# Attention finish: combining the two softmaxes in a side-split layout moved by DMA before the block transpose, with the Pool, DVE and SP schedules rearranged to match

A Trainium2 kernel in raw Bass, reviewed for correctness before it was run.

## The reference

~~~python
import numpy as np
import jax
import jax.numpy as jnp
def _softmax(x, axis=-1):
    return jax.nn.softmax(x, axis=axis)
def _gelu(x):
    return jax.nn.gelu(x, approximate=True)
def _silu(x):
    return jax.nn.silu(x)
def _sigmoid(x):
    return jax.nn.sigmoid(x)
def _layernorm(x, axis=-1, eps=1e-05):
    m = jnp.mean(x, axis=axis, keepdims=True)
    v = jnp.var(x, axis=axis, keepdims=True)
    return (x - m) / jnp.sqrt(v + eps)
def _scatter_add(tgt, idx, src, axis=0):
    return tgt.at[idx].add(src)
def _segment_sum(src, seg, n):
    return jax.ops.segment_sum(src, seg, n)
kernel_name = 'mk_sandwich_d1_jaxref_r4_3a0c24'
def setup_inputs(seed: int=0):
    np.random.seed(seed)
    _w = jnp.asarray
    def _L0_attn_setup():
        import jax, jax.numpy as jnp
        import numpy as np
        import math
        EMBED_DIM = 256
        NUM_HEADS = 16
        NUM_KV_HEADS = 16
        DEPTH = 12
        HEAD_DIM = EMBED_DIM // NUM_HEADS // 2
        LAMBDA_INIT = 0.8 - 0.6 * math.exp(-0.3 * DEPTH)
        EPS = 1e-05
        THETA = 0.0001
        def rope(q):
            b, s, h, d = q.shape
            pos = jnp.arange(s, dtype=jnp.float32)[:, None]
            freq = 1.0 / THETA ** (2.0 * jnp.arange(d // 2, dtype=jnp.float32) / d)
            ang = pos * freq
            cos = jnp.cos(ang)[None, :, None, :].astype(q.dtype)
            sin = jnp.sin(ang)[None, :, None, :].astype(q.dtype)
            qr = q.reshape(b, s, h, d // 2, 2)
            q0, q1 = (qr[..., 0], qr[..., 1])
            out = jnp.stack([q0 * cos - q1 * sin, q0 * sin + q1 * cos], axis=-1)
            return out.reshape(q.shape)
        key = jax.random.key(seed)
        ks = jax.random.split(key, 10)
        d = EMBED_DIM
        sd = 1.0 / math.sqrt(d)
        return {'x': jax.random.normal(ks[0], (1, 512, d), dtype=jnp.float32), 'Wq': jax.random.normal(ks[1], (d, d), dtype=jnp.float32) * sd, 'Wk': jax.random.normal(ks[2], (d, d), dtype=jnp.float32) * sd, 'Wv': jax.random.normal(ks[3], (d, d), dtype=jnp.float32) * sd, 'Wo': jax.random.normal(ks[4], (d, d), dtype=jnp.float32) * sd, 'lambda_q1': jax.random.normal(ks[5], (HEAD_DIM,), dtype=jnp.float32) * 0.1, 'lambda_k1': jax.random.normal(ks[6], (HEAD_DIM,), dtype=jnp.float32) * 0.1, 'lambda_q2': jax.random.normal(ks[7], (HEAD_DIM,), dtype=jnp.float32) * 0.1, 'lambda_k2': jax.random.normal(ks[8], (HEAD_DIM,), dtype=jnp.float32) * 0.1, 'subln_g': jnp.ones((2 * HEAD_DIM,), dtype=jnp.float32)}
    _L0_attn_in = _L0_attn_setup()
    def _L0_ffn_setup():
        import jax, jax.numpy as jnp
        import numpy as np
        B, S, D, E, H, K = (64, 512, 256, 32, 1024, 8)
        key = jax.random.key(seed)
        k0, k1, k2, k3 = jax.random.split(key, 4)
        x = jax.random.normal(k0, (B, S, D), jnp.float32)
        gate_w = jax.random.normal(k1, (E, D), jnp.float32) * (1.0 / np.sqrt(D))
        gate_b = jnp.zeros((E,), jnp.float32)
        w1 = jax.random.normal(k2, (E, D + 1, H), jnp.float32) * (1.0 / np.sqrt(D + 1))
        w2 = jax.random.normal(k3, (E, H + 1, D), jnp.float32) * (1.0 / np.sqrt(H + 1))
        return {'x': x, 'gate_w': gate_w, 'gate_b': gate_b, 'w1': w1, 'w2': w2}
    _L0_ffn_in = _L0_ffn_setup()
    _d = {'L0_attn_x': _L0_attn_in['x'], 'L0_attn_Wq': _L0_attn_in['Wq'], 'L0_attn_Wk': _L0_attn_in['Wk'], 'L0_attn_Wv': _L0_attn_in['Wv'], 'L0_attn_Wo': _L0_attn_in['Wo'], 'L0_attn_lambda_q1': _L0_attn_in['lambda_q1'], 'L0_attn_lambda_k1': _L0_attn_in['lambda_k1'], 'L0_attn_lambda_q2': _L0_attn_in['lambda_q2'], 'L0_attn_lambda_k2': _L0_attn_in['lambda_k2'], 'L0_attn_subln_g': _L0_attn_in['subln_g'], 'L0_ffn_gate_w': _L0_ffn_in['gate_w'], 'L0_ffn_gate_b': _L0_ffn_in['gate_b'], 'L0_ffn_w1': _L0_ffn_in['w1'], 'L0_ffn_w2': _L0_ffn_in['w2']}
    _x0 = _d['L0_attn_x']
    _d['L0_attn_x'] = jax.random.normal(jax.random.fold_in(jax.random.key(seed), 1), (16, 1024, 256), dtype=_x0.dtype)
    del _x0
    return _d
def reference(L0_attn_x, L0_attn_Wq, L0_attn_Wk, L0_attn_Wv, L0_attn_Wo, L0_attn_lambda_q1, L0_attn_lambda_k1, L0_attn_lambda_q2, L0_attn_lambda_k2, L0_attn_subln_g, L0_ffn_gate_w, L0_ffn_gate_b, L0_ffn_w1, L0_ffn_w2):
    def _L0_attn_ref(x, Wq, Wk, Wv, Wo, lambda_q1, lambda_k1, lambda_q2, lambda_k2, subln_g):
        import jax, jax.numpy as jnp
        import numpy as np
        import math
        EMBED_DIM = 256
        NUM_HEADS = 16
        NUM_KV_HEADS = 16
        DEPTH = 12
        HEAD_DIM = EMBED_DIM // NUM_HEADS // 2
        LAMBDA_INIT = 0.8 - 0.6 * math.exp(-0.3 * DEPTH)
        EPS = 1e-05
        THETA = 0.0001
        def rope(q):
            b, s, h, d = q.shape
            pos = jnp.arange(s, dtype=jnp.float32)[:, None]
            freq = 1.0 / THETA ** (2.0 * jnp.arange(d // 2, dtype=jnp.float32) / d)
            ang = pos * freq
            cos = jnp.cos(ang)[None, :, None, :].astype(q.dtype)
            sin = jnp.sin(ang)[None, :, None, :].astype(q.dtype)
            qr = q.reshape(b, s, h, d // 2, 2)
            q0, q1 = (qr[..., 0], qr[..., 1])
            out = jnp.stack([q0 * cos - q1 * sin, q0 * sin + q1 * cos], axis=-1)
            return out.reshape(q.shape)
        b, s, d = x.shape
        H, hd = (NUM_HEADS, HEAD_DIM)
        scaling = hd ** (-0.5)
        q = (x @ Wq).reshape(b, s, 2 * H, hd)
        k = (x @ Wk).reshape(b, s, 2 * NUM_KV_HEADS, hd)
        v = (x @ Wv).reshape(b, s, NUM_KV_HEADS, 2 * hd)
        q = rope(q).transpose(0, 2, 1, 3) * scaling
        k = rope(k).transpose(0, 2, 1, 3)
        v = v.transpose(0, 2, 1, 3)
        scores = jnp.einsum('bhqd,bhkd->bhqk', q, k)
        probs = jax.nn.softmax(scores.astype(jnp.float32), axis=-1).astype(scores.dtype)
        lam1 = jnp.exp(jnp.sum(lambda_q1 * lambda_k1))
        lam2 = jnp.exp(jnp.sum(lambda_q2 * lambda_k2))
        lam = (lam1 - lam2 + LAMBDA_INIT).astype(q.dtype)
        probs = probs.reshape(b, H, 2, s, s)
        w = probs[:, :, 0] - lam * probs[:, :, 1]
        attn = jnp.einsum('bhqk,bhkd->bhqd', w, v)
        rms = jax.lax.rsqrt(jnp.mean(attn * attn, axis=-1, keepdims=True) + EPS)
        attn = attn * rms * subln_g
        attn = attn * (1.0 - LAMBDA_INIT)
        attn = attn.transpose(0, 2, 1, 3).reshape(b, s, H * 2 * hd)
        return attn @ Wo
    def _L0_ffn_ref(x, gate_w, gate_b, w1, w2):
        import jax, jax.numpy as jnp
        import numpy as np
        B, S, D, E, H, K = (64, 512, 256, 32, 1024, 8)
        b, s, d = x.shape
        logits = jnp.einsum('bsd,ed->bse', x, gate_w) + gate_b
        probs = jax.nn.softmax(logits, axis=-2)
        vals_t, idx_t = jax.lax.top_k(probs.transpose(0, 2, 1), K)
        vals = vals_t.transpose(0, 2, 1)
        idx = idx_t.transpose(0, 2, 1)
        flat_idx = idx.reshape(b, K * E)
        tok = jnp.take_along_axis(x, flat_idx[:, :, None], axis=1)
        tok = tok.reshape(b, K, E, d)
        merged = jnp.einsum('bked,bke->bed', tok, vals)
        ones = jnp.ones(merged.shape[:-1] + (1,), merged.dtype)
        h = jnp.einsum('bei,eih->beh', jnp.concatenate([merged, ones], -1), w1)
        h = jax.nn.gelu(h, approximate=False)
        o = jnp.einsum('bej,ejo->beo', jnp.concatenate([h, ones], -1), w2)
        out_tok = jnp.einsum('beo,bke->bkeo', o, vals).reshape(b, K * E, d)
        out = jnp.zeros_like(x).at[jnp.arange(b)[:, None], flat_idx].add(out_tok)
        return out
    x = L0_attn_x
    x = x + _layernorm(_L0_attn_ref(_layernorm(x, axis=-1), L0_attn_Wq, L0_attn_Wk, L0_attn_Wv, L0_attn_Wo, L0_attn_lambda_q1, L0_attn_lambda_k1, L0_attn_lambda_q2, L0_attn_lambda_k2, L0_attn_subln_g), axis=-1)
    x = x + _layernorm(_L0_ffn_ref(_layernorm(x, axis=-1), L0_ffn_gate_w, L0_ffn_gate_b, L0_ffn_w1, L0_ffn_w2), axis=-1)
    return x
_drawn_inputs = setup_inputs
def setup_inputs(seed=0):
    import zlib
    import numpy as np
    out = dict(_drawn_inputs(seed))
    spreads = {'L0_attn_subln_g': (1.0, 0.2), 'L0_ffn_gate_b': (0.0, 2.0)}
    factors = {'L0_attn_lambda_q1': 5.168,
     'L0_attn_lambda_k1': 3.094,
     'L0_attn_lambda_q2': 3.675,
     'L0_attn_lambda_k2': 3.321}
    for name, (base, spread) in spreads.items():
        noise = np.random.default_rng([zlib.crc32(name.encode()), seed]).standard_normal(out[name].shape)
        drawn = base * np.exp(spread * noise) if base else spread * noise
        out[name] = jnp.asarray(drawn.astype(out[name].dtype))
    for name, factor in factors.items():
        out[name] = (out[name] * factor).astype(out[name].dtype)
    return out
~~~

## The kernel before

This version passed the check below.

Parts that the change does not touch are left out, as marked.

~~~python
import math
from contextlib import ExitStack
import numpy as np
import concourse.bass as bass
from concourse import mybir
F32 = mybir.dt.float32
BF16 = mybir.dt.bfloat16
ALU = mybir.AluOpType
ACT = mybir.ActivationFunctionType
AX = mybir.AxisListType
P = 128
S, D = 1024, 256
HEADS, HD = 16, 8
QKH = 2 * HEADS
VD = 2 * HD
EXPERTS, HIDDEN, TOPK = 32, 1024, 8
TILES = S // P
KC = D // P
HALF = S // 2
PARTS = 3
PAIR = 2
STACK_BUFS = 4
QUAD = 4
PRODUCTS = 6 * HD
SCORE_ROW, TRY_ROW = 0, 64
LAMBDA_INIT = 0.8 - 0.6 * math.exp(-0.3 * 12)
SCALE = HD ** -0.5
EPS = 1e-5
THETA = 0.0001
HALF_HD = HD // 2
def stack_loads(queue, q_scr, k_scr, first_head, q_stack, k_stack, loaded):
    heads_q = q_scr[bass.ds(first_head, QUAD)].rearrange("h r d s -> (r d) h s")
    heads_k = k_scr[bass.ds(first_head, QUAD)].rearrange("h r d s -> (r d) h s")
    for first_row in (SCORE_ROW, TRY_ROW):
        row = first_row
        for parts in (3, 2, 1):
            rows = parts * HD
            queue.dma_start(q_stack[row:row + rows].rearrange("r pair c s -> r (pair c) s"),
                            heads_q[0:rows]).then_inc(loaded, 16)
            row += rows
        row = first_row
# ... lines 42 to 46 left out
STACK_DMAS = 2 * (3 + 6)
FIRST_STACKS = 2
FIRST_TRIES = 2 * TILES
# ... lines 50 to 52 left out
class Build:
    def __init__(self, nc, io, batches, ctx):
        self.nc, self.io, self.B = nc, io, batches
        def shared(name, shape):
            return ctx.enter_context(nc.sbuf_tensor(name, shape, F32))
# ... lines 58 to 63 left out
        def scratch(name, shape, dtype):
            return nc.dram_tensor(name, shape, dtype).ap()
# ... lines 66 to 74 left out
    def project(self):
        nc, io, B = self.nc, self.io, self.B
        CHUNKS = 2 * KC
        RING = CHUNKS
        pairs = B // 2
        with ExitStack() as ctx:
            def sb(name, shape, dt=F32):
                return ctx.enter_context(nc.sbuf_tensor("pr_" + name, shape, dt))
            def sem(name):
                return ctx.enter_context(nc.semaphore("pr_" + name))
# ... lines 85 to 99 left out
            ps_t = ctx.enter_context(nc.psum_tensor("pr_ps_t", [P, 2, HALF], F32))
            ps_q = ctx.enter_context(nc.psum_tensor("pr_ps_q", [P, 2, S], F32))
            ps_v = ctx.enter_context(nc.psum_tensor("pr_ps_v", [P, 2, 2 * D], F32))
# ... lines 103 to 116 left out
            CONSTS, LATER = 6, 6 + PAIR + P // VD
# ... lines 118 to 132 left out
            def _(sp):
# ... lines 134 to 141 left out
                for h in range(P // VD):
                    sp.dma_start(self.gain[h * VD:(h + 1) * VD], io["subln_g"].rearrange("(d o) -> d o", o=1)).then_inc(
                        later_loaded, 16)
                sp.dma_start(self.gate_w[:], io["gate_wt"].rearrange("(k p) e -> p k e", p=P)).then_inc(later_loaded, 16)
# ... lines 146 to 153 left out
                sp.dma_start(self.k_stack[row:row + PARTS].rearrange("r u pair c s -> r (u pair c) s"),
                             ones[:].unsqueeze(1).to_broadcast([PARTS, QUAD * STACK_BUFS, S])).then_inc(later_loaded, 16)
                def load(n, u):
                    sp.wait_ge(xn_ready, 2 * (n - 1))
                    sp.dma_start(x_in[:, u], x[bass.ds(n, 1)].rearrange("o p t d -> (o p) t d")).then_inc(x_loaded[u], 16)
                def batch(n, u, more):
                    if more:
                        load(n + 3, 1 - u)
                    for ch in range(CHUNKS):
# ... lines 163 to 166 left out
                        for r in range(PARTS):
                            sp.dma_start(dst[:, r, side], parts[:, ch, r, :]).then_inc(parts_stored[ch], 16)
                        if ch == 1:
                            sp.wait_ge(v_copied, CHUNKS * (n + 1) + 2)
# ... lines 171 to 191 left out
            def _(pool):
# ... lines 193 to 197 left out
                def scale(m):
# ... lines 199 to 203 left out
                    pool.wait_ge(pool_step, m + 1)
                    nc.gpsimd.tensor_tensor(bias[:], neg_mean[:], rstd[:], ALU.mult).then_inc(rstd_done, 1)
                def add(c, ch):
                    pool.wait_ge(products_done, c + 2 - ch % 2 + 2)
                    out = rotated[:, ch // 2, ch % 2]
                    nc.gpsimd.tensor_tensor(out, out, from_odd[:, ch % 2], ALU.add if ch % 2 else ALU.subtract).then_inc(
                        add_done, 1)
                def third_part(c, ch):
# ... lines 212 to 232 left out
            def _(act):
# ... lines 234 to 237 left out
                for j in range(RING):
                    act.sem_inc(parts_stored[j], 16 * PARTS)
                def normalise(m, u, side):
                    act.wait_ge(rstd_done, m + 1)
                    if not (isinstance(m, int) and m == 0):
                        act.wait_ge(t_done, KC * (2 * m - 1 + side))
                    for t in range(side * TILES // 2, (side + 1) * TILES // 2):
                        last = nc.scalar.activation(xn[:, t], x_in[:, u, t], ACT.Identity, bias=bias[:, t:t + 1],
# ... lines 246 to 288 left out
            def _(dve):
# ... lines 290 to 292 left out
                def statistics(m, i, u):
# ... lines 294 to 307 left out
                    nc.vector.tensor_scalar(neg_mean[:], mean_var[:, :, 0], -1.0, None, ALU.mult)
                    nc.vector.tensor_scalar(var[:], mean_var[:, :, 1], EPS, None, ALU.add).then_inc(var_done, 1)
                def leave_out(c, ch):
                    dve.wait_ge(part1_done, c + 1)
# ... lines 312 to 314 left out
                def slot(n, i, u, ch, has, more, more2):
# ... lines 316 to 324 left out
                    if ch % 2 == 0 and has(4):
                        dve.wait_ge(rest_done, c - 2 + 2)
                    nc.vector.tensor_tensor(second, ps_q[:, ch % 2], (cos if ch % 2 else sin)[:], ALU.mult).then_inc(
                        products_done, 1)
                    if has(2):
# ... lines 330 to 401 left out
    def hold_for_route(self, tiles, semaphores):
        nc = self.nc
        def sb(name, shape):
            return tiles.enter_context(nc.sbuf_tensor("ro_" + name, shape, F32))
        def sem(name):
            return semaphores.enter_context(nc.semaphore("ro_" + name))
# ... lines 408 to 425 left out
    def output_weights(self, dve):
        self.nc.vector.tensor_scalar(self.wo[:].rearrange("p k n -> p (k n)"), self.wo_in[:].rearrange("p k n -> p (k n)"),
                                     self.gain[:], math.sqrt(VD) * (1.0 - LAMBDA_INIT), ALU.mult, ALU.mult).then_inc(
            self.wo_done, 1)
    def attend(self, block, semaphores):
        nc, io, B = self.nc, self.io, self.B
        quads = B * QKH // QUAD
        BUFS = STACK_BUFS
        AHEAD = 1
        GROUPS = 2 * TILES
        LAG = 2
        HEAD = 14
        HALVES = 2 * 2 * GROUPS
        SLOTS = 3
        E_BUFS = 16
        E_GROUPS = E_BUFS // QUAD
        TRIES = QUAD * TILES
        SIDE = TRIES // 2
        BLK = 32
        BLOCKS = HALF // BLK
        loops = quads // BUFS - 1
        PE_HEAD, ACT_HEAD, DVE_HEAD = 200, 144, 192
        with ExitStack() as ctx:
            def sb(name, shape, dt=F32):
                return ctx.enter_context(nc.sbuf_tensor("at_" + name, shape, dt))
            def sem(name):
                return semaphores.enter_context(nc.semaphore("at_" + name))
            q_stack, k_stack = self.q_stack, self.k_stack
            v = sb("v", [P, BUFS, 2, 3 * VD * TILES])
            e = sb("e", [P, E_BUFS, HALF])
            largest, largest_t = self.largest, sb("largest_t", [P, BLK])
            zeros, negated, rest = sb("zeros", [P, BLK]), sb("negated", [P, BLK]), sb("rest", [P, BLK])
            parts = sb("parts", [P, PARTS, BLK], BF16)
            sums, totals = sb("sums", [P, 2, HALF]), sb("totals", [P, 2, BLK])
            crossed, crossed_t = sb("crossed", [P, HALF + BLK]), sb("crossed_t", [P, HALF + BLK])
            second, both = sb("second", [P, BLOCKS, VD]), sb("both", [P, BLOCKS])
            attn_t = sb("attn_t", [P, BLOCKS // 2, 2, VD])
            attn, square = sb("attn", [P, BLOCKS, VD]), sb("square", [P, BLOCKS, VD])
            mean_eps, rms = sb("mean_eps", [P, BLOCKS]), sb("rms", [P, BLOCKS])
            sixteen_eps, minus_half = sb("sixteen_eps", [P, BLOCKS]), sb("minus_half", [P, BLOCKS])
            out = sb("out", [P, 2, HALF // 2])
            lam_in, lam_prod = sb("lam_in", [P, 4, HD]), sb("lam_prod", [P, 2, HD])
            lam_dot, lam_exp, neg_lam = sb("lam_dot", [P, 2]), sb("lam_exp", [P, 2]), sb("neg_lam", [P, 1])
            ps_e = ctx.enter_context(nc.psum_tensor("at_ps_e", [P, SLOTS, HALF], F32))
            ps_m = ctx.enter_context(nc.psum_tensor("at_ps_m", [P, 2, S], F32))
            ps_o = ctx.enter_context(nc.psum_tensor("at_ps_o", [P, HALF], F32))
            lam_loaded, lam_dots, lam_exps = sem("lam_loaded"), sem("lam_dots"), sem("lam_exps")
            lam_done, lam_step, ones_set = sem("lam_done"), sem("lam_step"), sem("ones_set")
            stacks_loaded = [sem(f"stacks_loaded{u}") for u in range(BUFS)]
            rows_loaded = [[sem(f"rows_loaded{c}{u}") for u in range(BUFS)] for c in range(2)]
            v_loaded = [sem(f"v_loaded{u}") for u in range(BUFS)]
            scores_done, exp_done, sums_done, sums_read = (sem("scores_done"), sem("exp_done"), sem("sums_done"),
                                                           sem("sums_read"))
            tries_done, max_done, max_turned, split_done = (sem("tries_done"), sem("max_done"), sem("max_turned"),
                                                            sem("split_done"))
            max_stored, attn_done, out_done = sem("max_stored"), sem("attn_done"), sem("out_done")
            out_stored, pool_step = [sem("out_stored0"), sem("out_stored1")], sem("pool_step")
            ONES = 6
            SPLIT_STEPS, FINISH_STEPS = 4, 11
            DVE_HEAD_PERIODS, TURN_SUMS, TURN_OUT = 12, 5, 11
            COPY_AT = QUAD * LAG - 1
            TOTAL_DMAS = 2 * QUAD
            passed = sem("passed")
            crossed_done, totals_moved, sums_turned = sem("crossed_done"), sem("totals_moved"), sem("sums_turned")
            def bank(u, j):
                at = HALVES * u + j
                return {BUFS * HALVES - 2: 0, BUFS * HALVES - 1: 2}.get(at, at % SLOTS)
            def scores_since(u, j):
                return {0: 2, 1: 4, BUFS * HALVES - 2: 2, BUFS * HALVES - 1: 4}.get(HALVES * u + j, SLOTS)
            @block.sync
            def _(sp):
                for j, name in enumerate(("lambda_q1", "lambda_k1", "lambda_q2", "lambda_k2")):
                    sp.dma_start(lam_in[:, j], io[name].unsqueeze(0).to_broadcast([P, HD])).then_inc(lam_loaded, 16)
                def load_stacks(n, u):
                    stack_loads(sp, self.q_scr, self.k_scr, QUAD * n, q_stack[:, u], k_stack[:, u], stacks_loaded[u])
                def load_rows(n, u, c):
                    sp.wait_ge(split_done, 2 * n + c + 1)
                    maxima = self.max_scr[bass.ds(2 * n + c, 1)]
                    by_block = maxima.rearrange("o r pair (t g q) -> g (o pair t) r q", t=TILES, q=BLK)
                    for g in range(P // BLK):
                        sp.dma_start(by_block[g], parts[BLK * g:BLK * g + SIDE]).then_inc(max_stored, 16)
                    sp.wait_ge(max_stored, 16 * (P // BLK) * (2 * n + c + 1))
                    row = SCORE_ROW + PRODUCTS
                    sp.dma_start(q_stack[row:row + PARTS, u, :, c], maxima.rearrange("o r pair s -> (o r) pair s")).then_inc(
                        rows_loaded[c][u], 16)
                def load_v(n, u):
                    sp.dma_start(v[:, u, :, VD * TILES:2 * VD * TILES],
                                 self.v_scr[bass.ds(2 * n, 2)].rearrange("h p m -> p h m")).then_inc(v_loaded[u], 16)
                def move_totals(n, c):
                    sp.wait_ge(sums_read, 2 * n + c + 1 + 1)
                    sp.sem_inc(passed, 1)
                    sp.wait_ge(crossed_done, 2 * n + 2)
                    for g in range(QUAD):
                        row = 32 * g + (0 if c else VD)
                        sp.dma_start(totals[32 * g:32 * g + BLOCKS, c], sums[row:row + 1, c]).then_inc(totals_moved, 16)
                def store(n, u):
                    sp.wait_ge(out_done, n + 1)
                    for g in range(QUAD):
                        rows = self.attn_scr[bass.ds(2 * VD * n + VD * (g // 2), VD)]
                        columns = rows[:, (g % 2) * HALF:(g % 2 + 1) * HALF]
                        sp.dma_start(columns.rearrange("v (s c) -> s v c", s=2),
                                     out[32 * g:32 * g + 32, u % 2]).then_inc(out_stored[u % 2], 16)
                def first_half(n, u, more):
                    move_totals(n, 0)
                    if more:
                        load_rows(n + AHEAD, (u + AHEAD) % BUFS, 0)
                        load_v(n + AHEAD, (u + AHEAD) % BUFS)
                def second_half(n, u, more, load):
                    move_totals(n, 1)
                    if more:
                        load_rows(n + AHEAD, (u + AHEAD) % BUFS, 1)
                    if load:
                        sp.wait_ge(scores_done, HALVES * (n + 1))
                        load_stacks(n + BUFS, u)
                sp.wait_ge(ones_set, ONES)
                for u in range(AHEAD):
                    load_v(u, u)
                    for c in range(2):
                        load_rows(u, u, c)
                for u in range(FIRST_STACKS, BUFS):
                    load_stacks(u, u)
                first_half(0, 0, True)
# ... lines 548 to 553 left out
                for u in range(BUFS):
                    n = BUFS * loops + u
                    if u == BUFS - 1:
                        for half in range(2):
                            sp.wait_ge(out_stored[half], 16 * QUAD * (1 + QKH // QUAD))
                        self.first_tokens(sp)
                    second_half(n, u, u < BUFS - AHEAD, False)
# ... lines 561 to 563 left out
                for u in range(2):
                    sp.wait_ge(out_stored[u], 16 * QUAD * (1 + quads // 2))
            @block.gpsimd
            def _(pool):
                nc.gpsimd.memset(v[:, :, :, 0:VD * TILES], 1.0).then_inc(ones_set, 1)
                nc.gpsimd.memset(v[:, :, :, 2 * VD * TILES:], 1.0).then_inc(ones_set, 1)
                nc.gpsimd.memset(totals[:], 1.0).then_inc(ones_set, 1)
                pool.sem_inc(crossed_done, 2)
                nc.gpsimd.memset(zeros[:], 0.0).then_inc(ones_set, 1)
                nc.gpsimd.memset(sixteen_eps[:], VD * EPS).then_inc(ones_set, 1)
                nc.gpsimd.memset(minus_half[:], -0.5).then_inc(ones_set, 1)
                pool.wait_ge(ones_set, ONES)
                def split(h, base):
                    pool.wait_ge(max_turned, h + 1)
                    nc.gpsimd.tensor_tensor(negated[:], zeros[:], largest_t[:], ALU.subtract).then_inc(pool_step, 1)
                    if not (isinstance(h, int) and h == 0):
                        pool.wait_ge(max_stored, 16 * (P // BLK) * h)
                    nc.gpsimd.tensor_tensor(parts[:, 0], zeros[:], largest_t[:], ALU.subtract).then_inc(pool_step, 1)
                    pool.wait_ge(pool_step, base + 2)
                    nc.gpsimd.tensor_tensor(rest[:], negated[:], parts[:, 0], ALU.subtract).then_inc(pool_step, 1)
                    pool.wait_ge(pool_step, base + 3)
                    nc.gpsimd.tensor_tensor(parts[:, 1], rest[:], zeros[:], ALU.add).then_inc(pool_step, 1)
                    pool.wait_ge(pool_step, base + 4)
                    nc.gpsimd.tensor_tensor(parts[:, 2], rest[:], parts[:, 1], ALU.subtract).then_inc(split_done, 1)
                def finish(n, base):
                    pool.wait_ge(sums_read, 2 * n + 2 + 1)
                    if not (isinstance(n, int) and n == 0):
                        pool.wait_ge(sums_turned, n)
                    nc.gpsimd.tensor_tensor(crossed[:, 0:HALF], sums[:, 0], sums[:, 1], ALU.mult).then_inc(crossed_done, 1)
                    pool.wait_ge(totals_moved, 16 * TOTAL_DMAS * (n + 1))
                    nc.gpsimd.tensor_tensor(crossed[:, HALF:], totals[:, 0], totals[:, 1], ALU.mult).then_inc(crossed_done, 1)
                    pool.wait_ge(sums_turned, n + 1)
                    by_block = crossed_t[:, 0:HALF].rearrange("p (b v) -> p b v", v=2 * VD)
                    s1_s2 = crossed_t[:, HALF:HALF + BLOCKS]
                    nc.gpsimd.tensor_tensor(second[:], by_block[:, :, VD:],
                                            neg_lam[:].unsqueeze(2).to_broadcast([P, BLOCKS, VD]), ALU.mult).then_inc(pool_step, 1)
                    nc.gpsimd.tensor_tensor(both[:], s1_s2, s1_s2, ALU.mult).then_inc(pool_step, 1)
                    pool.wait_ge(pool_step, base + 1)
                    nc.gpsimd.tensor_tensor(attn[:], by_block[:, :, 0:VD], second[:], ALU.add).then_inc(pool_step, 1)
                    pool.wait_ge(pool_step, base + 2)
                    nc.gpsimd.tensor_tensor(both[:], both[:], sixteen_eps[:], ALU.mult).then_inc(pool_step, 1)
                    pool.wait_ge(pool_step, base + 3)
                    nc.gpsimd.tensor_tensor(square[:], attn[:], attn[:], ALU.mult).then_inc(pool_step, 1)
                    step = 5
                    width = VD // 2
                    while width:
                        pool.wait_ge(pool_step, base + step)
                        nc.gpsimd.tensor_tensor(square[:, :, 0:width], square[:, :, 0:width], square[:, :, width:2 * width],
                                                ALU.add).then_inc(pool_step, 1)
                        step, width = step + 1, width // 2
                    pool.wait_ge(pool_step, base + step)
                    nc.gpsimd.tensor_tensor(mean_eps[:], square[:, :, 0], both[:], ALU.add).then_inc(pool_step, 1)
                    pool.wait_ge(pool_step, base + step + 1)
                    nc.gpsimd.tensor_tensor(rms[:], mean_eps[:], minus_half[:], ALU.pow).then_inc(pool_step, 1)
                    pool.wait_ge(pool_step, base + step + 2)
                    nc.gpsimd.tensor_tensor(attn_t[:].rearrange("p b s v -> p s b v"),
                                            attn[:].rearrange("p (s b) v -> p s b v", s=2),
                                            rms[:].rearrange("p (s b) -> p s b", s=2).unsqueeze(3).to_broadcast(
                                                [P, 2, BLOCKS // 2, VD]),
                                            ALU.mult).then_inc(attn_done, 1)
                def turn(n, rows, base):
                    if rows:
                        for c in range(2):
                            split(2 * (n + AHEAD) + c, base)
                            base = base + SPLIT_STEPS
                    finish(n, base)
                for h in range(2 * AHEAD):
                    split(h, SPLIT_STEPS * h)
                pool.wait_ge(lam_done, 1)
                start, steps = 2 * AHEAD * SPLIT_STEPS, 2 * SPLIT_STEPS + FINISH_STEPS
                with hinted(nc, pool, 0, loops) as i:
                    for u in range(BUFS):
                        turn(BUFS * i + u, True, start + steps * (BUFS * i + u))
                for u in range(BUFS):
                    n = BUFS * loops + u
                    if u == BUFS - 1:
                        self.route_constants(pool)
                    turn(n, u < BUFS - AHEAD, start + steps * n - 2 * SPLIT_STEPS * max(0, u - (BUFS - AHEAD)))
            @block.scalar
            def _(act):
# ... lines 644 to 647 left out
                def exponentials(n, u, first, end):
                    for j in range(first, end):
                        act.wait_ge(scores_done, HALVES * n + j + 1)
                        if j % QUAD == 0:
                            act.wait_ge(sums_done, GROUPS * n + j // QUAD + 1 - E_GROUPS + E_GROUPS)
                        nc.scalar.activation(e[:, j % E_BUFS], ps_e[:, bank(u, j)], ACT.Exp,
                                             scale=SCALE).then_inc(exp_done, 1)
                def copy_sums(n, c):
                    act.wait_ge(sums_done, GROUPS * n + TILES * (c + 1) + E_GROUPS)
                    act.wait_ge(crossed_done, 2 * n + 2)
                    nc.scalar.copy(sums[:, c], ps_o[:]).then_inc(sums_read, 1)
                def turn(n, u, last):
                    exponentials(n, u, COPY_AT, HALVES // 2 + COPY_AT)
# ... lines 661 to 672 left out
            def _(dve):
                dve.sem_inc(max_done, 2 + FIRST_TRIES)
                for u in range(2):
                    dve.sem_inc(out_stored[u], 16 * QUAD)
                def maximum(m, u, j):
                    dve.wait_ge(tries_done, TRIES * m + j + 1)
                    nc.vector.reduce_max(largest[:, u % 2, j // SIDE, j % SIDE:j % SIDE + 1], ps_m[:, j % 2], AX.X).then_inc(max_done, 1)
                def turn_maxima(m, u, c):
                    dve.wait_ge(max_done, TRIES * m + SIDE * (c + 1) + 2)
                    if not (isinstance(m, int) and m == 0 and c == 0):
                        dve.wait_ge(split_done, 2 * m + c)
                    nc.vector.transpose(largest_t[:], largest[:, u % 2, c]).then_inc(max_turned, 1)
                def turn_sums(n):
                    dve.wait_ge(crossed_done, 2 * (n + 1) + 2)
                    nc.vector.transpose(crossed_t[:], crossed[:]).then_inc(sums_turned, 1)
                def turn_out(n, u):
                    dve.wait_ge(attn_done, n + 1)
                    dve.wait_ge(out_stored[u % 2], 16 * QUAD * ((n + 2 - u % 2) // 2))
                    nc.vector.transpose(out[:, u % 2], attn_t[:].rearrange("p b s v -> p (b s v)")).then_inc(out_done, 1)
                def period(n, u, g, tries, rows=True, last_quad=True, this_quad=True):
                    if tries:
                        maximum(n + AHEAD, u + AHEAD, 2 * g)
                    if g == LAG and rows:
                        turn_maxima(n, u, 1)
                    if g == TILES + LAG and tries:
                        turn_maxima(n + 1, u + 1, 0)
                    if g == TURN_SUMS and last_quad:
                        turn_sums(n - 1)
                    if g == TURN_OUT and last_quad:
                        turn_out(n - 1, u - 1)
                    if tries:
# ... lines 704 to 715 left out
                nc.vector.tensor_scalar(neg_lam[:], lam_exp[:, 1:2], lam_exp[:, 0:1], -LAMBDA_INIT, ALU.subtract,
                                        ALU.add).then_inc(lam_done, 1)
                for g in range(DVE_HEAD_PERIODS):
                    period(0, 0, g, True, rows=False, last_quad=False)
                def turn(n, u, tries, next_tries, rows):
                    for g in range(DVE_HEAD_PERIODS, GROUPS):
                        period(n, u, g, tries, rows)
# ... lines 723 to 735 left out
            def _(pe):
# ... lines 737 to 748 left out
                def weighted_sums(i, u, g, columns):
# ... lines 750 to 755 left out
                    if columns.start == 0:
                        pe.wait_ge(exp_done, HALVES * n + QUAD * (g + 1) + SLOTS)
                    first = (0 if c else VD * TILES) + kt
                    for tile in range(QUAD):
# ... lines 760 to 814 left out
    def route(self, block, semaphores):
        nc, io, B = self.nc, self.io, self.B
        merged_t = self.merged_t
        TURN = 4
        ROWS = PAIR * EXPERTS
        turns = B // TURN
        BANKS = TILES // 2
        SIDE = TILES // 2
        TRANSPOSES, MERGES = 4, 3
        TURN_USES = TURN * TRANSPOSES + 2 * MERGES
        with ExitStack() as ctx:
            def sb(name, shape, dt=F32):
                return ctx.enter_context(nc.sbuf_tensor("ro_" + name, shape, dt))
            def sem(name):
                return semaphores.enter_context(nc.semaphore("ro_" + name))
# ... lines 830 to 846 left out
            ps_y = ctx.enter_context(nc.psum_tensor("ro_ps_y", [P, TILES, D], F32))
            ps_t = ctx.enter_context(nc.psum_tensor("ro_ps_t", [P, 2, HALF], F32))
            ps_l = ctx.enter_context(nc.psum_tensor("ro_ps_l", [P, S], F32))
# ... lines 850 to 923 left out
            def _(pool):
# ... lines 925 to 927 left out
                def one(i, u, y, norm, turn, gate):
                    n = TURN * i + u
                    steps = 7 * n - 1 if norm else 0
                    def scale(side, links):
                        tiles = slice(side * SIDE, (side + 1) * SIDE)
                        pool.wait_ge(y_var_done, 2 * n + side + 1)
                        nc.gpsimd.tensor_tensor(y_var[:, tiles], y_mv[:, tiles, 1], eps[:, tiles], ALU.add).then_inc(pool_step, 1)
                        pool.wait_ge(pool_step, links + 1)
                        nc.gpsimd.tensor_tensor(y_rstd[:, tiles], y_var[:, tiles], minus_half[:, tiles], ALU.pow).then_inc(
                            pool_step, 1)
                        pool.wait_ge(pool_step, links + 2)
                        nc.gpsimd.tensor_tensor(y_shift[:, tiles], y_mv[:, tiles, 0], y_rstd[:, tiles], ALU.mult).then_inc(
                            pool_step, 1)
                        pool.wait_ge(pool_step, links + 3)
# ... lines 942 to 946 left out
                    if norm:
                        pool.wait_ge(x_var_done, n)
                        nc.gpsimd.tensor_tensor(x_var[:], x_mv[:, :, 1], eps[:], ALU.add).then_inc(pool_step, 1)
                        pool.wait_ge(pool_step, steps + 1)
                        nc.gpsimd.tensor_tensor(x_rstd[:], x_var[:], minus_half[:], ALU.pow).then_inc(x_rstd_done, 1)
                        steps = steps + 1
                    if y:
                        scale(1, steps)
                        pool.wait_ge(x_loaded[u % 2], 16 * (2 * i + u // 2 + 1))
                        for side in range(2):
                            tiles = slice(side * SIDE, (side + 1) * SIDE)
                            pool.wait_ge(z_done, 2 * n + side + 1 + 2)
                            nc.gpsimd.tensor_tensor(x1[:, u % 2, tiles], x1[:, u % 2, tiles], x_in[:, u % 2, tiles],
                                                    ALU.add).then_inc(x1_done, 1)
                rounds(pool, one)
            @block.scalar
            def _(act):
# ... lines 964 to 966 left out
                def one(i, u, y, norm, turn, gate):
# ... lines 968 to 970 left out
                    end = TRANSPOSES if turn else 0
                    def norm_y(side):
                        act.wait_ge(y_rstd_done, 2 * n + side + 1)
                        for t in range(side * SIDE, (side + 1) * SIDE):
                            out = nc.scalar.activation(x1[:, u % 2, t], ps_y[:, t], ACT.Identity, bias=y_bias[:, t:t + 1],
# ... lines 976 to 1005 left out
            def _(dve):
                for j in range(2):
                    dve.sem_inc(picked_stored[j], 16)
                def one(i, u, y, norm, turn, gate):
                    n = TURN * i + u
                    q = 2 * i - 2 + u // 2
                    b = (u - 1) % 2
                    def y_statistics(side):
                        for bank in range(side * BANKS // 2, (side + 1) * BANKS // 2):
                            dve.wait_ge(y_done, BANKS * n + bank + 1)
                            for t in (2 * bank, 2 * bank + 1):
                                out = nc.vector.bn_stats(y_stats[:, t], ps_y[:, t])
                        out.then_inc(y_step, 1)
                        dve.wait_ge(y_step, 2 * n + side + 1)
                        dve.sem_inc(passed, 1)
                        for t in range(side * SIDE, (side + 1) * SIDE):
# ... lines 1022 to 1025 left out
                    if gate and u % 2 == 1:
# ... lines 1027 to 1034 left out
                        nc.vector.scalar_tensor_tensor(out=picked[:, u // 2], in0=others[:], scalar=inv_total[:],
                                                       in1=weights[:], op0=ALU.mult, op1=ALU.mult).then_inc(picked_done, 1)
                    if norm:
                        for side in range(2):
                            dve.wait_ge(x1_done, 2 * (n - 1) + side + 1)
                            for t in range(side * SIDE, (side + 1) * SIDE):
                                out = nc.vector.bn_stats(x_stats[:, t], x1[:, b, t])
# ... lines 1042 to 1049 left out
                    if gate and u % 2 == 0:
                        dve.wait_ge(logits_done, q + 1)
                        nc.vector.tensor_scalar(logits[:], ps_l[0:ROWS], gate_b[:], None, ALU.add).then_inc(logits_read, 1)
                        dve.wait_ge(logits_read, q + 1)
                        dve.sem_inc(passed, 1)
                        nc.vector.max(out=top[:], in_=logits[:]).then_inc(gate_step, 1)
                        dve.wait_ge(gate_step, 4 * q + 1)
                        nc.vector.tensor_scalar(neg_max[:], top[:, 0:1], -1.0, None, ALU.mult).then_inc(max_done, 1)
                    if norm:
                        dve.wait_ge(x_rstd_done, n)
# ... lines 1060 to 1133 left out
    def experts(self):
# ... lines 1135 to 1137 left out
        JC = HIDDEN // P
        with ExitStack() as ctx:
            def sb(name, shape, dt=F32):
                return ctx.enter_context(nc.sbuf_tensor("ex_" + name, shape, dt))
            def sem(name):
                return ctx.enter_context(nc.semaphore("ex_" + name))
# ... lines 1144 to 1149 left out
            ps_h = ctx.enter_context(nc.psum_tensor("ex_ps_h", [P, HIDDEN], F32))
            ps_t = ctx.enter_context(nc.psum_tensor("ex_ps_t", [P, JC, P], F32))
            ps_o = ctx.enter_context(nc.psum_tensor("ex_ps_o", [P, HALF], F32))
# ... lines 1153 to 1221 left out
            def _(dve):
                dve.sem_inc(o_copied, 1)
                with hinted(nc, dve, 0, quads // 2) as i:
                    for u in range(2):
# ... lines 1226 to 1233 left out
                        nc.vector.scalar_tensor_tensor(out=out[:, u], in0=row_sum[:].to_broadcast([P, D]), scalar=-1.0 / D,
                                                       in1=ps_o[:, 0:D], op0=ALU.mult, op1=ALU.add).then_inc(o_copied, 1)
            @block.tensor
            def _(pe):
# ... lines 1238 to 1276 left out
    def scatter(self):
        nc, io, B = self.nc, self.io, self.B
        BUFS = 4
        RING = 4
        SIDE = TILES // 2
        with ExitStack() as ctx:
            def sb(name, shape, dt=F32):
                return ctx.enter_context(nc.sbuf_tensor("sc_" + name, shape, dt))
            def sem(name):
                return ctx.enter_context(nc.semaphore("sc_" + name))
# ... lines 1287 to 1292 left out
            ps = ctx.enter_context(nc.psum_tensor("sc_ps", [P, RING, SIDE, D], F32))
# ... lines 1294 to 1302 left out
            UNITS = 2 * BUFS
            LAST = SIDE - 1
# ... lines 1305 to 1332 left out
            def _(pool):
# ... lines 1334 to 1341 left out
                def residual(m, i, k):
# ... lines 1343 to 1346 left out
                    tiles = slice(t0, t0 + LAST)
                    nc.gpsimd.tensor_tensor(out[:, u, tiles], out[:, u, tiles], x1[:, u, tiles], ALU.add).then_inc(added, 1)
                def unit(i, k, first=False):
                    m = UNITS * i + k
# ... lines 1351 to 1377 left out
            def _(dve):
# ... lines 1379 to 1390 left out
                def variance(m, k):
                    dve.wait_ge(mean_done, m + 1)
                    nc.vector.tensor_scalar(var[:, k % 2], mean_var[:, k % 2, :, 1], EPS, None, ALU.add).then_inc(var_done, 1)
                def apply(m, i, k):
                    u, t = k // 2, k % 2 * SIDE + LAST
# ... lines 1396 to 1400 left out
                    nc.vector.scalar_tensor_tensor(out=out[:, u, t], in0=ps[:, k % RING, LAST],
                                                   scalar=rstd[:, k % RING, LAST:LAST + 1], in1=x1[:, u, t],
                                                   op0=ALU.mult, op1=ALU.add).then_inc(applied, 1)
                def unit(i, k, before=2):
                    m = UNITS * i + k
# ... lines 1406 to 1440 left out
def build(nc, io, batches):
    with ExitStack() as ctx:
        b = Build(nc, io, batches, ctx)
        with (nc.sbuf_tensor("w1_first", [P, 4, KC, HIDDEN], F32) as b.w1_first,
              nc.sbuf_tensor("w2_first", [P, 4, HIDDEN // P, D], F32) as b.w2_first):
# ... lines 1446 to 1450 left out
            with nc.sbuf_tensor("merged_t", [P, KC, EXPERTS, 32], F32) as b.merged_t:
# ... lines 1452 to 1456 left out
                with nc.sbuf_tensor("x1_ring", [P, 4, TILES, D], F32) as b.x1_ring:
                    b.experts()
                    b.scatter()
def constants():
# ... lines 1461 to 1464 left out
    return {
        "ident": np.eye(P, dtype=np.float32),
        "cos": np.tile(cos, (P // HALF_HD, 1)).astype(np.float32),
        "sin": np.tile(sin, (P // HALF_HD, 1)).astype(np.float32),
        "one_hot": np.repeat(np.eye(EXPERTS, dtype=np.float32)[:, :, None], 32, axis=2),
    }
_NAMES = {"x": "L0_attn_x", "Wq": "L0_attn_Wq", "Wk": "L0_attn_Wk", "Wv": "L0_attn_Wv", "Wo": "L0_attn_Wo",
# ... lines 1472 to 1474 left out
def kernel(**inputs):
# ... lines 1476 to 1484 left out
    io = {name: nc.dram_tensor(f"in_{name}", a.shape, mybir.dt.from_np(a.dtype), kind="ExternalInput").ap()
          for name, a in arrays.items()}
    batches = arrays["x"].shape[0]
    io["out"] = nc.dram_tensor("out", (batches, S, D), F32, kind="ExternalOutput").ap()
# ... lines 1489 to 1492 left out
~~~

## The change

The tail of each quad of score heads used to transpose all 544 columns of products and subtract the second softmax afterwards. The new version moves the products with small SBUF-to-SBUF DMAs so that the two query halves sit on the two 16-partition sides, combines the softmaxes there, and transposes only 288 columns. The result leaves the transpose already in the order that the output transpose needs, so the last multiply becomes a plain contiguous write. On Pool the products are issued between the two maxima splits, so that the DMAs run while the second split is computed.

~~~diff
--- before.py
+++ after.py
@@ -456,12 +456,13 @@
             largest, largest_t = self.largest, sb("largest_t", [P, BLK])
             zeros, negated, rest = sb("zeros", [P, BLK]), sb("negated", [P, BLK]), sb("rest", [P, BLK])
             parts = sb("parts", [P, PARTS, BLK], BF16)
             sums, totals = sb("sums", [P, 2, HALF]), sb("totals", [P, 2, BLK])
-            crossed, crossed_t = sb("crossed", [P, HALF + BLK]), sb("crossed_t", [P, HALF + BLK])
-            second, both = sb("second", [P, BLOCKS, VD]), sb("both", [P, BLOCKS])
-            attn_t = sb("attn_t", [P, BLOCKS // 2, 2, VD])
-            attn, square = sb("attn", [P, BLOCKS, VD]), sb("square", [P, BLOCKS, VD])
+            crossed, by_side = sb("crossed", [P, HALF]), sb("by_side", [P, 2, HALF // 2])
+            joined, joined_t = sb("joined", [P, HALF // 2 + BLK]), sb("joined_t", [P, HALF // 2 + BLK])
+            second, both = sb("second", [P, HALF // 2]), sb("both", [P, BLOCKS])
+            attn_t = sb("attn_t", [P, BLOCKS, VD])
+            square = sb("square", [P, BLOCKS, VD])
             mean_eps, rms = sb("mean_eps", [P, BLOCKS]), sb("rms", [P, BLOCKS])
             sixteen_eps, minus_half = sb("sixteen_eps", [P, BLOCKS]), sb("minus_half", [P, BLOCKS])
             out = sb("out", [P, 2, HALF // 2])
             lam_in, lam_prod = sb("lam_in", [P, 4, HD]), sb("lam_prod", [P, 2, HD])
@@ -480,12 +481,14 @@
                                                             sem("split_done"))
             max_stored, attn_done, out_done = sem("max_stored"), sem("attn_done"), sem("out_done")
             out_stored, pool_step = [sem("out_stored0"), sem("out_stored1")], sem("pool_step")
             ONES = 6
-            SPLIT_STEPS, FINISH_STEPS = 4, 11
+            SPLIT_STEPS, FINISH_STEPS = 4, 10
             DVE_HEAD_PERIODS, TURN_SUMS, TURN_OUT = 12, 5, 11
             COPY_AT = QUAD * LAG - 1
             TOTAL_DMAS = 2 * QUAD
+            SIDE_DMAS = 4 * QUAD
+            sides_moved, joined_done = sem("sides_moved"), sem("joined_done")
             passed = sem("passed")
             crossed_done, totals_moved, sums_turned = sem("crossed_done"), sem("totals_moved"), sem("sums_turned")
             def bank(u, j):
                 at = HALVES * u + j
@@ -517,8 +520,19 @@
                     sp.wait_ge(crossed_done, 2 * n + 2)
                     for g in range(QUAD):
                         row = 32 * g + (0 if c else VD)
                         sp.dma_start(totals[32 * g:32 * g + BLOCKS, c], sums[row:row + 1, c]).then_inc(totals_moved, 16)
+                def move_sides(n):
+                    sp.wait_ge(crossed_done, 2 * n + 1 + 2)
+                    if not (isinstance(n, int) and n == 0):
+                        sp.sem_inc(passed, 1)
+                        sp.wait_ge(joined_done, n)
+                    for g in range(QUAD):
+                        for softmax in range(2):
+                            for side in range(2):
+                                sp.dma_start(by_side[32 * g + VD * side:32 * g + VD * (side + 1), softmax],
+                                             crossed[32 * g + VD * softmax:32 * g + VD * (softmax + 1),
+                                                     side * HALF // 2:(side + 1) * HALF // 2]).then_inc(sides_moved, 16)
                 def store(n, u):
                     sp.wait_ge(out_done, n + 1)
                     for g in range(QUAD):
                         rows = self.attn_scr[bass.ds(2 * VD * n + VD * (g // 2), VD)]
@@ -531,8 +545,9 @@
                         load_rows(n + AHEAD, (u + AHEAD) % BUFS, 0)
                         load_v(n + AHEAD, (u + AHEAD) % BUFS)
                 def second_half(n, u, more, load):
                     move_totals(n, 1)
+                    move_sides(n)
                     if more:
                         load_rows(n + AHEAD, (u + AHEAD) % BUFS, 1)
                     if load:
                         sp.wait_ge(scores_done, HALVES * (n + 1))
@@ -584,28 +599,32 @@
                     pool.wait_ge(pool_step, base + 3)
                     nc.gpsimd.tensor_tensor(parts[:, 1], rest[:], zeros[:], ALU.add).then_inc(pool_step, 1)
                     pool.wait_ge(pool_step, base + 4)
                     nc.gpsimd.tensor_tensor(parts[:, 2], rest[:], parts[:, 1], ALU.subtract).then_inc(split_done, 1)
-                def finish(n, base):
+                def products(n):
                     pool.wait_ge(sums_read, 2 * n + 2 + 1)
                     if not (isinstance(n, int) and n == 0):
+                        pool.wait_ge(sides_moved, 16 * SIDE_DMAS * n)
+                    nc.gpsimd.tensor_tensor(crossed[:], sums[:, 0], sums[:, 1], ALU.mult).then_inc(crossed_done, 1)
+                def join(n, base):
+                    pool.wait_ge(totals_moved, 16 * TOTAL_DMAS * (n + 1))
+                    if not (isinstance(n, int) and n == 0):
                         pool.wait_ge(sums_turned, n)
-                    nc.gpsimd.tensor_tensor(crossed[:, 0:HALF], sums[:, 0], sums[:, 1], ALU.mult).then_inc(crossed_done, 1)
-                    pool.wait_ge(totals_moved, 16 * TOTAL_DMAS * (n + 1))
-                    nc.gpsimd.tensor_tensor(crossed[:, HALF:], totals[:, 0], totals[:, 1], ALU.mult).then_inc(crossed_done, 1)
+                    nc.gpsimd.tensor_tensor(joined[:, HALF // 2:], totals[:, 0], totals[:, 1], ALU.mult).then_inc(crossed_done, 1)
+                    pool.wait_ge(sides_moved, 16 * SIDE_DMAS * (n + 1))
+                    nc.gpsimd.tensor_tensor(second[:], by_side[:, 1], neg_lam[:].to_broadcast([P, HALF // 2]), ALU.mult).then_inc(
+                        pool_step, 1)
+                    pool.wait_ge(pool_step, base + 1)
+                    nc.gpsimd.tensor_tensor(joined[:, 0:HALF // 2], by_side[:, 0], second[:], ALU.add).then_inc(joined_done, 1)
+                def finish(n, base):
                     pool.wait_ge(sums_turned, n + 1)
-                    by_block = crossed_t[:, 0:HALF].rearrange("p (b v) -> p b v", v=2 * VD)
-                    s1_s2 = crossed_t[:, HALF:HALF + BLOCKS]
-                    nc.gpsimd.tensor_tensor(second[:], by_block[:, :, VD:],
-                                            neg_lam[:].unsqueeze(2).to_broadcast([P, BLOCKS, VD]), ALU.mult).then_inc(pool_step, 1)
-                    nc.gpsimd.tensor_tensor(both[:], s1_s2, s1_s2, ALU.mult).then_inc(pool_step, 1)
-                    pool.wait_ge(pool_step, base + 1)
-                    nc.gpsimd.tensor_tensor(attn[:], by_block[:, :, 0:VD], second[:], ALU.add).then_inc(pool_step, 1)
+                    attn = joined_t[:, 0:HALF // 2].rearrange("p (b v) -> p b v", v=VD)
+                    s1_s2 = joined_t[:, HALF // 2:HALF // 2 + BLOCKS].rearrange("p (s b) -> p b s", s=2)
+                    nc.gpsimd.tensor_tensor(both[:].rearrange("p (b s) -> p b s", s=2), s1_s2, s1_s2, ALU.mult).then_inc(pool_step, 1)
+                    nc.gpsimd.tensor_tensor(square[:], attn, attn, ALU.mult).then_inc(pool_step, 1)
                     pool.wait_ge(pool_step, base + 2)
                     nc.gpsimd.tensor_tensor(both[:], both[:], sixteen_eps[:], ALU.mult).then_inc(pool_step, 1)
-                    pool.wait_ge(pool_step, base + 3)
-                    nc.gpsimd.tensor_tensor(square[:], attn[:], attn[:], ALU.mult).then_inc(pool_step, 1)
-                    step = 5
+                    step = 4
                     width = VD // 2
                     while width:
                         pool.wait_ge(pool_step, base + step)
                         nc.gpsimd.tensor_tensor(square[:, :, 0:width], square[:, :, 0:width], square[:, :, width:2 * width],
@@ -615,18 +634,18 @@
                     nc.gpsimd.tensor_tensor(mean_eps[:], square[:, :, 0], both[:], ALU.add).then_inc(pool_step, 1)
                     pool.wait_ge(pool_step, base + step + 1)
                     nc.gpsimd.tensor_tensor(rms[:], mean_eps[:], minus_half[:], ALU.pow).then_inc(pool_step, 1)
                     pool.wait_ge(pool_step, base + step + 2)
-                    nc.gpsimd.tensor_tensor(attn_t[:].rearrange("p b s v -> p s b v"),
-                                            attn[:].rearrange("p (s b) v -> p s b v", s=2),
-                                            rms[:].rearrange("p (s b) -> p s b", s=2).unsqueeze(3).to_broadcast(
-                                                [P, 2, BLOCKS // 2, VD]),
+                    nc.gpsimd.tensor_tensor(attn_t[:], attn, rms[:].unsqueeze(2).to_broadcast([P, BLOCKS, VD]),
                                             ALU.mult).then_inc(attn_done, 1)
                 def turn(n, rows, base):
                     if rows:
-                        for c in range(2):
-                            split(2 * (n + AHEAD) + c, base)
-                            base = base + SPLIT_STEPS
+                        split(2 * (n + AHEAD), base)
+                    products(n)
+                    if rows:
+                        split(2 * (n + AHEAD) + 1, base + SPLIT_STEPS)
+                        base = base + 2 * SPLIT_STEPS
+                    join(n, base)
                     finish(n, base)
                 for h in range(2 * AHEAD):
                     split(h, SPLIT_STEPS * h)
                 pool.wait_ge(lam_done, 1)
@@ -683,13 +702,15 @@
                         dve.wait_ge(split_done, 2 * m + c)
                     nc.vector.transpose(largest_t[:], largest[:, u % 2, c]).then_inc(max_turned, 1)
                 def turn_sums(n):
                     dve.wait_ge(crossed_done, 2 * (n + 1) + 2)
-                    nc.vector.transpose(crossed_t[:], crossed[:]).then_inc(sums_turned, 1)
+                    dve.sem_inc(passed, 1)
+                    dve.wait_ge(joined_done, n + 1)
+                    nc.vector.transpose(joined_t[:], joined[:]).then_inc(sums_turned, 1)
                 def turn_out(n, u):
                     dve.wait_ge(attn_done, n + 1)
                     dve.wait_ge(out_stored[u % 2], 16 * QUAD * ((n + 2 - u % 2) // 2))
-                    nc.vector.transpose(out[:, u % 2], attn_t[:].rearrange("p b s v -> p (b s v)")).then_inc(out_done, 1)
+                    nc.vector.transpose(out[:, u % 2], attn_t[:].rearrange("p b v -> p (b v)")).then_inc(out_done, 1)
                 def period(n, u, g, tries, rows=True, last_quad=True, this_quad=True):
                     if tries:
                         maximum(n + AHEAD, u + AHEAD, 2 * g)
                     if g == LAG and rows:
~~~

## The check

The check is the build for the chip, then a run in the instruction-level simulator with its race detector on. The run must end, and the outputs must be finite and agree with the reference within bounds. The ways it can end:

A. it passes
B. a data race: two accesses to the same memory (SBUF, PSUM or DRAM) that nothing orders, a PSUM bank conflict among them
C. a semaphore race: a wait that different increments can meet, or an increment or clear that is not ordered with a wait and can change what the wait sees
D. deadlock or hang: instructions wait on each other for ever, whether the build finds the cycle, the simulator stops, or the run times out
E. NaN or inf turns up in an output or on the way
F. wrong values: finite, but they differ from the reference by more than the check allows
G. a read of memory that was never written or still holds another tile's data, or an access out of bounds
H. the build refuses the kernel: no space, an operand or instruction that the hardware rules do not allow, or a check of the builder such as low-precision accumulation
I. the chip stops the program with an error

## The review, before the run

**Layout.** `move_sides` puts softmax `m`, side `s`, value `v` at `by_side[32g+16s+v, m, c]`, for query 256s+c. After the 32x32 transpose, `joined_t[32g+q, 32b+16s+v]` holds query 256s+32b+q, so `(b v)` with v=16 has block index 2b+s.

The totals block has column 256+k for query 32k+q, with k=8s+b. The view `"p (s b) -> p b s"`, written to `both` as `"p (b s)"`, also gives index 2b+s. The output transpose then gives `out[32g+16s+v, 32b+q]`, which `store` expects. The arithmetic is unchanged.

**Initialisation.** The 16 DMAs fill all 128 rows of both halves of `by_side`. `joined` is written over columns 0..255 and 256..287. The unused rows of `totals` keep the memset 1.0. 288 columns are nine whole blocks.

**pool_step.** The increments are `second` 1, `both` 2, `square` 3, scaled `both` 4, four folds 5 to 8, `mean_eps` 9 and `rms` 10. This matches `FINISH_STEPS` = 10. The fold waits start at `step = 4`, after which `square` is complete. With rows, `base` advances by 8 before `join`. The last quad has no splits, and its starting base still counts the preceding ones correctly.

**crossed_done.** It is primed with 2; products bring it to 2n+3 and totals to 2n+4. `move_sides` waits for 2n+3, a newly used odd value. Both increments are Pool's own, in order. The old code relied on the same property when it waited for `base + 1` with two increments already issued.

**Reuse.**
- `crossed`: `products(n)` waits `sides_moved, 16 * SIDE_DMAS * n`. Safe.
- `by_side`: SP waits `joined_done, n`; the add behind it had waited for `second`. Safe.
- `joined`: `join` waits `sums_turned, n`. Safe.
- `joined_t`: its last reader is now the `attn_t` multiply. DVE runs `turn_out(n-1)`, which waits `attn_done`, at period 11, before `turn_sums(n)` at period 5 of the next quad. Safe.
- `second`: DVE's wait on `joined_done`, then Pool's on `sums_turned`, order its reuse. Safe.
- `sums` and `totals`: the 2n+2 waits still cover both readers.

**sides_moved.** 4·2·2 = 16 DMAs of 16 make 256 per quad. The next quad's DMAs need `joined_done`, so two quads never mix in one count. Over 128 quads it ends at 32768, twice the visible peak of `max_stored` and `totals_moved` (16384). No shown line sets a limit on semaphore values, so a signed 16-bit limit is a residual worry.

**Deadlock.** `split(2n+3)` now follows `products(n)`, hence `sums_read` 2n+3. The visible `COPY_AT` = 7 suggests that the second copy comes after only the first few exponentials of quad n+1, which use softmax 0 and need only `split(2n+2)`. SP already waited for that same copy in `move_totals(n, 1)` before loading the second rows. `move_sides(n)` adds waits only on Pool work before `split(2n+3)`. DVE reaches `turn_maxima` at period 2 before `turn_sums` at 5. No cycle is found.

**Space.** The affected tiles grow from 2112 to 2368 words, or 1 KiB per partition. The stacks, `e`, and the first expert weights already take much of SBUF. The Trainium skill's SBUF page gives about 208 KiB usable, and some allocations are not visible. Two more semaphores are minor.

**Route overlap.** Every access to the new tiles precedes `attn_done` for the last quad. The route writers of their bytes likely follow through DVE program order.

The least trusted place is the `sides_moved` range, together with the extra SBUF. Neither is contradicted by visible code.

A 82%, B 4%, C 2%, D 4%, E 0.5%, F 2%, G 1%, H 4%, I 0.5%

Forecast: A

## The result

The version passed the check. It also gave the right result on a Trainium2 chip.

## Which parts matter

Each of these was run through the same check:

- the change without its part at lines 521 to 535 (from `def store(n, u):`) of the kernel before: deadlocked ("DeadlockException: Deadlock detected! / simulate(): machine quiescent with 10 timeline(s) still parked — deadlock: /   core 0 I-2039: parked on SemWait { wait: SyncWait { sync_type: semaphore, id: 165, ant_name: Some("at_sums_read"), wait_mode: sem_ge_reg, wait_value: None, wait_reg: Some("SP_tmp_1972") }, receive_overhead_ns: 0 }")

## Why

**The handshake over `by_side`, which the run with a part left out decides.** The only added lines in the removed range are the definition of `move_sides` and its call in `second_half`. Without them nothing raises `sides_moved`, and the run deadlocks.

In code order, Pool runs `products(0)`, the split with index 3, then `join(0)`. There it multiplies the totals and waits `sides_moved` for 256. `joined_done` therefore stays at 0. DVE calls `turn_sums(0)` at period 5 of quad 1 and waits `joined_done, n + 1`, that is 1, before its later maxima. By inference (the PE lines are left out), PE then runs short of `max_done`, ACT's next `copy_sums` lacks `sums_done`, and `sums_read` stops rising.

SP comes to its next `move_totals` after this and parks on `at_sums_read`, as printed. The message gives a register instead of a value and names one of ten parked timelines, so it fits this chain without proving each link.

**Ordering of the moves.** `products(n)` raises `crossed_done` to 2n+3, and `move_sides` waits `2 * n + 1 + 2`. Waiting for 2n+2 would let the DMAs read `crossed` before the product (not run). The next write to `crossed` waits `16 * SIDE_DMAS * n`. The next write to `by_side` waits `joined_done, n`, raised by an add that waited for `second`, so both readers are finished.

**Counts.** There are 16 DMAs of 16, so 256 per quad, and `joined_done` keeps the next quad's DMAs out of the count. At the reference's 16 batches there are 128 quads, and the last `join` waits for 32768. The pass shows no limit below that, provided the run used that shape.

**`pool_step`.** The steps are `second` 1, `both` 2, `square` 3, scaled `both` 4, four folds to 8, `mean_eps` 9 and `rms` 10. Leaving `FINISH_STEPS` at 11 would put the next quad's `base` one too high. Its first split would then wait `base + 2` with one increment too few (not run). Leaving `step = 5` would wait for a fifth step before the first fold could raise it (not run).

**Reuse of `joined` and `joined_t`.** `join` waits `sums_turned, n` before writing `joined`. DVE waits for `attn_done` in `turn_out(n - 1)` before `turn_sums(n)` overwrites `joined_t`. DVE's added wait on `joined_done` matters because, of `joined`, `crossed_done` at 2n+4 covers the totals columns and not the add. Without it the transpose could read `joined` before the add (not run).

**Indices.** Columns 0..255 of `joined_t` run over (b, side, v), so the block index is 2b+s. The totals arrive as 8s+b, and `"p (s b) -> p b s"` puts `both` in the same order.

**Not settled.** `both` enters only the epsilon term. The pass shows correct output, but no run shows whether the check would notice that term in the wrong order. No run removes the waits one at a time.

## On a chip

This version also gave the right result on a Trainium2 chip, so a wrong result is not open for the run made. The Trainium skill's DMA page says that an intermediate semaphore count does not tell which bytes have landed; `join` waits for the full 256 of each quad, so the code does not lean on that. Whether the extra small DMAs and Pool's shared SBUF port make the kernel faster or slower is shown by nothing here.

## The review in hindsight

The forecast was right. The step that decided it was the count of the new handshake: "The next quad's DMAs need `joined_done`, so two quads never mix in one count", joined with the walk from 1 to 10 over `pool_step`. These are the places where a number too high would hang Pool and one too low could release it early. The run without `move_sides` confirms that the handshake is load-bearing.

The deadlock paragraph asked the useful question, what each new SP wait needs, and answered it with Pool work that precedes `split(2n+3)`.

Of the two residual worries, the added 1 KiB per partition was closed by the pass, and so was the 32768 peak provided the run used 16 batches. The review gave them as unknowns and did not turn them into a forecast, which suited the lines visible.

One thing is thin. The review derives the index 2b+s for the totals, but it does not say that this path touches only the epsilon term. A pass is therefore weaker evidence for that index than for the main layout.

## What to carry to other kernels

When a stage is cut in two with DMAs between, write down for each new buffer who fills it, who reads it and which wait lets it be filled again. Then check that every new wait has an issuer that is actually called: here, without the issuing block, the printed wait was on `at_sums_read`, not on `sides_moved`, the semaphore whose issuer was missing. When steps are removed from a counted chain, recount the chain and its per-trip constant together. For several DMAs on one semaphore, wait for the full total and keep the next group out of the count; the Trainium skill's DMA page warns that increments of a later DMA in flight can fill an earlier one's count.
